# A change to a kernel

A Trainium2 kernel in raw Bass. Each change is traced through the code before it is run; then its result is given, and at the end why.

## The inputs

From the reference program:

~~~python
kernel_name = 'mk_xattn_seq_d2_seqx_r2_2a613f'
~~~

The reference program's inputs, by name, type and shape:

~~~text
x: float32 [2, 2048, 512]
ctx_1024: float32 [2, 77, 512]
mask_BxSxS2_ik0: int32 [2, 2048, 77]
L0_xattn_Wq: float32 [512, 512]
L0_xattn_bq: float32 [512]
L0_xattn_Wk: float32 [512, 512]
L0_xattn_bk: float32 [512]
L0_xattn_Wv: float32 [512, 512]
L0_xattn_bv: float32 [512]
L1_xattn_W_qkv: float32 [1536, 512]
L1_xattn_b_qkv: float32 [1536]
L1_xattn_W_o: float32 [512, 512]
L1_xattn_b_o: float32 [512]
L1_xattn_ln_gamma: float32 [512]
L1_xattn_ln_beta: float32 [512]
~~~

## The kernel

This version passes the check below. Parts that the changes do not touch are left out, as marked.

~~~python
from contextlib import ExitStack
import concourse.bass as bass
from concourse import mybir
F32 = mybir.dt.float32
F32R = mybir.dt.float32r
I32 = mybir.dt.int32
ALU = mybir.AluOpType
ACT = mybir.ActivationFunctionType
AX_X = mybir.AxisListType.X
BATCH, SEQ, DIM, KEYS = 2, 2048, 512, 77
HEADS = 16
HEAD_DIM = DIM // HEADS
P = 128
CH = DIM // P
GROUP_HEADS = P // HEAD_DIM
TILES = 4
BLOCK = TILES * P
BLOCKS = BATCH * SEQ // BLOCK
UNITS = BLOCKS * CH
GCOLS = GROUP_HEADS * KEYS
REST = HEAD_DIM
TAIL = KEYS - REST
AROWS = KEYS + TAIL
BROWS = KEYS + REST
QUERY = OUTPUT = 3 * CH + 2
NEG = -1000000000.0
# ... lines 27 to 33 stand in the diff
PADDED = PARTS * Q
LEFT = KEYS - (PARTS - 1) * Q
PAIRS = GROUP_HEADS // 2
HALVES = 2
CT = 2 * P
PV = 512 - P
SPREADS = 7
LAST = BLOCKS - 1
def xattn_kernel(nc, xT, x, mask, ctxT, w0k, w0q, w0v, w1q, w1k, w1v, w1o, cols, rows, out):
    with ExitStack() as ctx:
        def sb(name, shape, dt=F32, stack=ctx):
            return stack.enter_context(nc.sbuf_tensor(name, shape, dt))
        def sem(name):
            return ctx.enter_context(nc.semaphore(name))
        with ExitStack() as prep:
            raw1 = sb("raw1", [P, CH, DIM], F32, prep)
            raw3 = sb("raw3", [P, CH, DIM], F32, prep)
            ctxT_sb = sb("ctxT_sb", [P, CH, BATCH * KEYS], F32, prep)
            v1T = sb("v1T", [P, CH, BATCH * KEYS], F32, prep)
# ... lines 53 to 70 left out
        wo_h = sb("wo_h", [P, CH, DIM], F32R)
# ... lines 72 to 74 left out
        u_a = sb("u_a", [AROWS, BATCH, DIM], F32R)
        u_b = sb("u_b", [BROWS, BATCH, DIM], F32R)
# ... lines 77 to 79 left out
        v1 = sb("v1", [P, BATCH, PARTS, DIM])
        cols_sb = sb("cols_sb", [P, 6, CH])
        rows_sb = sb("rows_sb", [P, 2, DIM])
        bk1_scaled = sb("bk1_scaled", [P, CH])
        ident = sb("ident", [P, P])
# ... lines 85 to 91 left out
        m0 = sb("m0", [P, TILES, KEYS])
        stat0 = sb("stat0", [P, 3, TILES])
        p0_a = sb("p0_a", [AROWS, 2, BLOCK], F32R)
        p0_b = sb("p0_b", [BROWS, 2, BLOCK], F32R)
# ... lines 96 to 107 left out
        ps_q = ctx.enter_context(nc.psum_tensor("ps_q", [P, 512], F32))
        ps_hi = ctx.enter_context(nc.psum_tensor("ps_hi", [P, 2, 512], F32))
        ps_mid = ctx.enter_context(nc.psum_tensor("ps_mid", [P, 4, 512], F32))
        ps_out = ctx.enter_context(nc.psum_tensor("ps_out", [P, 512], F32))
        ps_s = [ps_mid[:, 0], ps_mid[:, 1], ps_hi[:, 0], ps_hi[:, 1]]
        ps_ab = ps_mid[:, 2:4]
        bank = [ps_q] + ps_s + [ps_mid[:, 2], ps_mid[:, 3], ps_out]
# ... lines 115 to 118 left out
        ld_w1k, ld_w1v, ld_w1o = sem("ld_w1k"), sem("ld_w1v"), sem("ld_w1o")
        ld_xT, ld_mask, ld_bo = sem("ld_xT"), sem("ld_mask"), sem("ld_bo")
# ... lines 121 to 123 left out
        u_stacked, v0_stacked, p0_stacked = [sem("u_stacked0"), sem("u_stacked1")], sem("v0_stacked"), sem("p0_stacked")
        v1_spread, pad_zero, half_done = sem("v1_spread"), sem("pad_zero"), sem("half_done")
        stored = [sem(f"stored{t}") for t in range(TILES)]
        mm_k0T, mm_a0, mm_c0, mm_v0T = sem("mm_k0T"), sem("mm_a0"), sem("mm_c0"), sem("mm_v0T")
        mm_v0, mm_u, mm_k1T, mm_v1T, mm_v1 = sem("mm_v0"), sem("mm_u"), sem("mm_k1T"), sem("mm_v1T"), sem("mm_v1")
        k0T_ready, v0T_ready, k1T_ready, v1T_ready = sem("k0T_ready"), sem("v0T_ready"), sem("k1T_ready"), sem("v1T_ready")
        wq_h_ready, wo_h_ready, u_h_ready = sem("wq_h_ready"), sem("wo_h_ready"), sem("u_h_ready")
        bk1_ready = sem("bk1_ready")
        a0_ready, c0_ready, bq0_ready, u_ready, v0o_ready = sem("a0_ready"), sem("c0_ready"), sem("bq0_ready"), sem("u_ready"), sem("v0o_ready")
        v0_h_ready, v0_ready = sem("v0_h_ready"), sem("v0_ready")
        v1_ready, wo_ready = sem("v1_ready"), sem("wo_ready")
        wq_ready, wq_l_ready, warm_ready = sem("wq_ready"), sem("wq_l_ready"), sem("warm_ready")
        ident_zero, ident_ready, const_ready = sem("ident_zero"), sem("ident_ready"), sem("const_ready")
        q_done, s_done, t_done, pv_done, out_done = sem("q_done"), sem("s_done"), sem("t_done"), sem("pv_done"), sem("out_done")
        l0_done, p0t_done = sem("l0_done"), sem("p0t_done")
        q_ready, exp_done, cth_ready = sem("q_ready"), sem("exp_done"), sem("cth_ready")
        xh_ready, exp0_done, p0h_ready, z_done = sem("xh_ready"), sem("exp0_done"), sem("p0h_ready"), sem("z_done")
        max_done, rcp_done = sem("max_done"), sem("rcp_done")
        ctl_ready, y_done, bn_done, nb_done = sem("ctl_ready"), sem("y_done"), sem("bn_done"), sem("nb_done")
# ... lines 143 to 147 left out
        add0_done, sel0_done, max0_done, sub0_done = sem("add0_done"), sem("sel0_done"), sem("max0_done"), sem("sub0_done")
        sum0_done, rcp0_done, prob0_done, p0l_ready = sem("sum0_done"), sem("rcp0_done"), sem("prob0_done"), sem("p0l_ready")
        prob_done, xl_ready = sem("prob_done"), sem("xl_ready")
        rs_done, gamma_done, beta_done = sem("rs_done"), sem("gamma_done"), sem("beta_done")
        def units(i, k):
            return TURN * i + k
# ... lines 154 to 157 left out
        def blocks(i, b):
            return 2 * i + b
        def wait(eng, semaphore, count):
            if not (type(count) is int and count <= 0):
                eng.wait_ge(semaphore, count)
# ... lines 163 to 166 left out
        def block_exists(i, b):
            return type(i) is not int or 0 <= b < BLOCKS
        def slot(r, n):
            return (n - r) % PARTS if r < PARTS else n
        def in_two(ap):
            return ap.rearrange("p (u i r) -> p i u r", i=2, r=Q)
        def two_banks(banks):
            return banks[:, :, 0:CT].rearrange("p i (u r) -> p i u r", r=Q)
        def in_four(ap):
# ... lines 176 to 185 stand in the diff
            return ap.bitcast(F32)
        def wide(ap, n):
            return ap.unsqueeze(2).to_broadcast([ap.shape[0], ap.shape[1], n])
        block = ctx.enter_context(nc.Block())
        @block.sync
        def _(sp):
            sp.dma_start(ctxT_sb[:], ctxT.rearrange("(c p) k -> p c k", p=P)).then_inc(ld_ctx, 16)
            for c in range(0, CH, 2):
                sp.dma_start(raw0[:, c], w0k.rearrange("(c p) e -> c p e", p=P)[c]).then_inc(ld_w0k[c], 16)
            for c in range(CH):
                sp.dma_start(raw1[:, c], w0q.rearrange("(c p) e -> c p e", p=P)[c]).then_inc(ld_w0q[c], 16)
            sp.dma_start(x_raw[:].rearrange("p c t -> p (c t)"), xT[0, 0]).then_inc(ld_xT, 16)
# ... lines 198 to 206 left out
            def next_x(i, b, first, last):
                if not block_exists(i, b + 1):
                    return
                j = i + (b + 1) // 2
                wait(sp, xl_ready, CH * blocks(i, b) + last)
                wait(sp, l0_done, blocks(i, b + 1))
                sp.dma_start(x_raw[:, first:last].rearrange("p c t -> p (c t)"),
                             xT[(b + 1) % 2, j, :, first * BLOCK:last * BLOCK]).then_inc(ld_xT, 16)
            def next_mask(i, b):
                if not block_exists(i, b + 1):
                    return
                j = i + (b + 1) // 2
                wait(sp, sel0_done, blocks(i, b + 1))
                sp.dma_start(mask_sb[:].rearrange("p t k -> p (t k)"), mask[(b + 1) % 2, j]).then_inc(ld_mask, 16)
# ... lines 221 to 232 left out
            def stack_weights(a, b, own, done, remaining, count):
                sp.wait_ge(remaining, count)
                move(a[KEYS:AROWS, own], rest[0:TAIL, own], done)
                move(b[KEYS:BROWS, own], rest[TAIL:KEYS, own], done)
            def stack_probs(i, b):
                if not block_exists(i, b):
                    return
                wait(sp, p0h_ready, blocks(i, b) + 1)
                move(p0_a[KEYS:AROWS, b % 2], p0_a[0:TAIL, b % 2], p0_stacked)
                move(p0_b[KEYS:BROWS, b % 2], p0_a[TAIL:KEYS, b % 2], p0_stacked)
# ... lines 243 to 251 left out
            def spread(to, n, frm, count):
                sp.dma_start(v1[to:to + count, :, n], v1[frm:frm + count, :, 0]).then_inc(v1_spread, 16)
            sp.wait_ge(v1_ready, BATCH)
# ... lines 255 to 257 left out
            spread(0, 2, 2 * Q, LEFT)
            spread(3 * Q, 0, 0, Q)
            spread(3 * Q, 1, Q, Q)
# ... lines 261 to 279 stand in the diff
                        load_rows(i, 0, t)
                if g == 3 and b == LAST - 1:
                    sp.wait_ge(xl_ready, CH * BLOCKS)
                    sp.wait_ge(xh_ready, CH * BLOCKS)
                    last_x = x[LAST % 2, TILES * (LAST // 2):TILES * (LAST // 2 + 1)]
# ... lines 285 to 290 left out
                if b > 1:
                    if g < 2:
                        load_rows(i, b - 1, g)
# ... lines 294 to 299 stand in the diff
                sp.wait_ge(last_beta_done, t + 1)
                sp.dma_start(out[LAST % 2, LAST // 2, t], last_y[:, t, :]).then_inc(stored[t], 16)
            store(0, LAST - 1, 1)
            store_last(0)
            store(0, LAST - 1, 2)
            store_last(1)
            store(0, LAST - 1, 3)
# ... lines 307 to 311 left out
        def _(pool):
# ... lines 313 to 342 left out
            def affine(i, b, t):
                if not block_exists(i, b):
                    return
                m = TILES * blocks(i, b) + t
                wait(pool, z_done, m + 1)
                nc.gpsimd.tensor_tensor(y[:, t], y[:, t], rows_sb[:, 0], ALU.mult).then_inc(gamma_done, 1)
                wait(pool, gamma_done, m + 1)
                nc.gpsimd.tensor_tensor(y[:, t], y[:, t], rows_sb[:, 1], ALU.add).then_inc(beta_done, 1)
# ... lines 351 to 353 left out
            def step(i, k):
# ... lines 355 to 380 left out
                if g == 3 and b < LAST:
                    affine(i, b - 1, 1)
                if k == 0:
                    for c in range(CH):
                        wo_rest(c)
# ... lines 386 to 393 stand in the diff
            pool.wait_ge(mm_k1T, 2)
            pool.wait_ge(v0o_ready, BATCH)
            nc.gpsimd.memset(prob[:].rearrange("p a t h k -> p (a t h) k")[:, :, KEYS:PADDED], 0.0).then_inc(pad_zero, 1)
            pool.wait_ge(const_ready, 1)
            for k in range(UNITS):
# ... lines 399 to 401 left out
        def _(act):
            act.dma_start(cols_sb[:].rearrange("p a c -> p (a c)"), cols).then_inc(ld_cols, 16)
            for c in range(1, CH, 2):
                act.dma_start(raw0[:, c], w0k.rearrange("(c p) e -> c p e", p=P)[c]).then_inc(ld_w0k[c], 16)
            def leave(banks, made, to, bias, ready, scale=1.0, first=0, last=CH):
                for c in range(first, last):
                    act.wait_ge(made, c // 2 + 1)
                    src = banks[c // 2][:, 0:2 * BATCH * KEYS].rearrange("p (e k) -> p e k", e=2)[:, c % 2]
                    nc.scalar.activation(to[:, c], src, ACT.Identity, bias=bias[:, c:c + 1], scale=scale).then_inc(ready, 1)
            def round_first_x():
                act.wait_ge(ld_xT, 16)
                for c in range(CH):
                    nc.scalar.activation(x_h[:, 0, c], x_raw[:, c], ACT.Copy).then_inc(xh_ready, 1)
            def exp0(i, b):
                if not block_exists(i, b):
                    return
                wait(act, sub0_done, blocks(i, b) + 1)
                nc.scalar.activation(m0[:], m0[:], ACT.Exp).then_inc(exp0_done, 1)
            def round_p0(i, b):
# ... lines 421 to 427 stand in the diff
                wait(act, q_done, units(i, k) + 1)
                nc.scalar.activation(q[:, k % 2], ps_q[:], ACT.Identity,
                                     bias=cols_sb[:, 3, k % CH:k % CH + 1]).then_inc(q_ready, 1)
            act.wait_ge(ld_cols, 16)
            nc.scalar.activation(bk1_scaled[:], cols_sb[:, 4], ACT.Copy, scale=SCALE).then_inc(bk1_ready, 1)
            for c in range(CH):
                act.wait_ge(mm_k0T, c + 1)
                nc.scalar.activation(k0T[:, c], bank[1 + c][:, 0:BATCH * KEYS], ACT.Identity,
                                     bias=cols_sb[:, 1, c:c + 1]).then_inc(k0T_ready, 1)
# ... lines 437 to 441 left out
            def round_u(b):
                act.wait_ge(mm_u, b + 1)
                nc.scalar.activation(u_a[0:KEYS, b], ps_out[0:KEYS, :], ACT.Copy).then_inc(u_h_ready, 1)
# ... lines 445 to 457 left out
            def exps(i, k, h):
# ... lines 459 to 466 left out
            def round_ct(i, k):
                if not unit_exists(i, k):
                    return
                wait(act, pv_done, units(i, k) + 1)
                nc.scalar.activation(rows_of_context(k, ct_h[:, k // CH % 2, k % CH]), banks_of_context(k), ACT.Copy).then_inc(cth_ready, 1)
            def round_x(i, b, first, last):
                if not block_exists(i, b):
                    return
                wait(act, ld_xT, 32 * blocks(i, b) + 16)
                wait(act, q_done, CH * blocks(i, b - 1))
                for c in range(first, last):
                    nc.scalar.activation(x_h[:, b % 2, c], x_raw[:, c], ACT.Copy).then_inc(xh_ready, 1)
            def normalise(i, b, t):
                if not block_exists(i, b):
                    return
# ... lines 482 to 498 stand in the diff
                    round_x(i, b + 1, 2, CH)
# ... lines 500 to 512 stand in the diff
                if g == 2 and b == LAST:
                    normalise(i, b - 1, 0)
                    normalise(i, b - 1, 1)
                if g == 3 and b < LAST:
# ... lines 517 to 526 stand in the diff
        def _(dve):
            def layer0_leave(i, b):
                if not block_exists(i, b):
                    return
                n = blocks(i, b)
                v = slice(b % 2 * KEYS, (b % 2 + 1) * KEYS)
                wait(dve, l0_done, n + 1)
                nc.vector.tensor_tensor(m0[:], ps_out[:, 0:TILES * KEYS].rearrange("p (t k) -> p t k", k=KEYS),
                                        c0[:, v].unsqueeze(1).to_broadcast([P, TILES, KEYS]), ALU.add).then_inc(add0_done, 1)
            def layer0_negative(i, b):
                if not block_exists(i, b):
                    return
                wait(dve, ld_mask, 16 * (blocks(i, b) + 1))
                nc.vector.tensor_scalar(n0[:], mask_sb[:], 0.0, NEG, ALU.is_equal, ALU.mult).then_inc(neg0_done, 1)
            def layer0_mask(i, b):
                if not block_exists(i, b):
                    return
                n = blocks(i, b)
                wait(dve, add0_done, n + 1)
                wait(dve, neg0_done, n + 1)
                nc.vector.scalar_tensor_tensor(out=m0[:], in0=n0[:], scalar=0.0, in1=m0[:],
                                               op0=ALU.is_equal, op1=ALU.mult).then_inc(kept0_done, 1)
            def layer0_select(i, b):
# ... lines 550 to 556 left out
            def layer0_shift(i, b):
                if not block_exists(i, b):
                    return
                n = blocks(i, b)
                wait(dve, max0_done, n + 1)
                nc.vector.tensor_tensor(m0[:], m0[:], wide(stat0[:, 0], KEYS), ALU.subtract).then_inc(sub0_done, 1)
            def layer0_probs(i, b):
                if not block_exists(i, b):
                    return
                n = blocks(i, b)
                wait(dve, exp0_done, n + 1)
                nc.vector.reduce_sum(stat0[:, 1], m0[:], AX_X).then_inc(sum0_done, 1)
                wait(dve, sum0_done, n + 1)
                nc.vector.reciprocal(stat0[:, 2], stat0[:, 1]).then_inc(rcp0_done, 1)
                wait(dve, rcp0_done, n + 1)
                nc.vector.tensor_tensor(m0[:], m0[:], wide(stat0[:, 2], KEYS), ALU.mult).then_inc(prob0_done, 1)
            def p0_rest(i, b):
# ... lines 574 to 580 stand in the diff
            dve.wait_ge(ld_cols, 16)
            nc.vector.tensor_copy(bq0_wide[:], wide(cols_sb[:, 0], P)).then_inc(bq0_ready, 1)
            for c in range(CH):
                dve.wait_ge(mm_a0, c + 1)
                nc.vector.tensor_copy(a0[:, c], (bank[5:8] + bank[0:1])[c][:, 0:BATCH * KEYS]).then_inc(a0_ready, 1)
            dve.wait_ge(mm_c0, 1)
            nc.vector.tensor_copy(c0[:], bank[1][:, 0:BATCH * KEYS]).then_inc(c0_ready, 1)
# ... lines 588 to 592 left out
            def u_rest(b):
                dve.wait_ge(u_h_ready, b + 1)
                if b == 1:
                    dve.wait_ge(v0_stacked, 32)
                nc.vector.tensor_tensor(rest[:, b], ps_out[0:KEYS, :], f32(u_a[0:KEYS, b]), ALU.subtract).then_inc(u_ready, 1)
            def u_again(b):
                nc.vector.tensor_copy(u_b[0:KEYS, b], f32(u_a[0:KEYS, b])).then_inc(u_copied, 1)
# ... lines 600 to 623 left out
            def largest(i, k, h):
                if not unit_exists(i, k):
                    return
                wait(dve, s_done, units(i, k) + 1)
                nc.vector.reduce_max(mx[:, k % 2, h], ps_s[h][:, 0:TILES * KEYS].rearrange("p (t k) -> p t k", k=KEYS),
                                     AX_X, negate=True).then_inc(max_done, 1)
# ... lines 630 to 639 left out
            def inverse_sums(i, k, h):
                if not unit_exists(i, k):
                    return
                wait(dve, exp_done, heads(i, k, h) + 1)
                nc.vector.reciprocal(rc[:, k % 2, h], sm[:, k % 2, h]).then_inc(rcp_done, 1)
            def ct_rest(i, k):
                if not unit_exists(i, k):
                    return
                wait(dve, cth_ready, units(i, k) + 1)
                nc.vector.tensor_tensor(rows_of_context(k, ct_l[:, k // CH % 2, k % CH]), banks_of_context(k),
                                        rows_of_context(k, f32(ct_h[:, k // CH % 2, k % CH])), ALU.subtract).then_inc(ctl_ready, 1)
            def residual(i, b, t):
                if not block_exists(i, b):
                    return
                m = TILES * blocks(i, b) + t
                wait(dve, out_done, m + 1)
                wait(dve, ld_x[t], 16 * (blocks(i, b) + 1))
                nc.vector.tensor_tensor(y[:, t], ps_out[:], y[:, t], ALU.add).then_inc(y_done, 1)
            def statistics(i, b, t):
                if not block_exists(i, b):
                    return
                m = TILES * blocks(i, b) + t
                wait(dve, y_done, m + 1)
                nc.vector.bn_stats(bn6[:, t], y[:, t]).then_inc(bn_done, 1)
            def variance(i, b, h):
# ... lines 665 to 667 left out
                for t in (2 * h, 2 * h + 1):
                    wait(dve, bn_done, TILES * blocks(i, b) + t + 1)
                    nc.vector.bn_aggr(mv[:, t], bn6[:, t]).then_inc(mv_done, 1)
                wait(dve, mv_done, 2 * (n + 1))
                nc.vector.tensor_scalar(ve[:, own], mv[:, own, 1], LN_EPS, None, ALU.add).then_inc(var_done, 1)
            def offset(i, b, h):
                if not block_exists(i, b):
                    return
                own = slice(2 * h, 2 * h + 2)
# ... lines 677 to 685 stand in the diff
                    residual(i, b - 1, 2)
# ... lines 687 to 694 stand in the diff
                    residual(i, b - 1, 1)
# ... lines 696 to 707 stand in the diff
                    layer0_shift(i, b + 1)
                if g == 2:
                    statistics(i, b - 1, 1)
                    variance(i, b - 1, 0)
                if g == 3:
# ... lines 713 to 728 stand in the diff
                if g == 1:
                    statistics(i, b - 1, 0)
                if g == 2:
                    layer0_probs(i, b + 1)
            def last_step():
                k = UNITS - 1
                residual(0, LAST - 1, 2)
# ... lines 736 to 758 stand in the diff
                    last_gamma(t)
                    last_beta(t)
            def last_residual(t):
                dve.wait_ge(last_open, t + 1)
                dve.wait_ge(ld_last, 16)
                nc.vector.tensor_tensor(last_out[t][:], last_out[t][:], last_y[:, t], ALU.add).then_inc(last_added, 1)
            def last_statistics(t):
                dve.wait_ge(out_done, TILES * LAST + t + 1)
                nc.vector.bn_stats(bn6[:, t], last_out[t][:]).then_inc(bn_done, 1)
            def last_moments(t):
                dve.wait_ge(bn_done, TILES * LAST + t + 1)
                nc.vector.bn_aggr(last_mv[:, t], bn6[:, t]).then_inc(last_mv_done, 1)
                dve.wait_ge(last_mv_done, t + 1)
                nc.vector.tensor_scalar(last_ve[:, t:t + 1], last_mv[:, t, 1:2], LN_EPS, None, ALU.add).then_inc(last_ve_done, 1)
            def last_gamma(t):
                nc.vector.scalar_tensor_tensor(out=last_y[:, t], in0=last_out[t], scalar=last_mv[:, t, 0:1],
                                               in1=rows_sb[:, 0], op0=ALU.subtract, op1=ALU.mult).then_inc(last_gamma_done, 1)
            def last_beta(t):
                dve.wait_ge(last_rs_done, t + 1)
# ... lines 778 to 784 stand in the diff
        def _(pe):
            def project(banks, weights, moving, made, loaded, first=0, last=CH):
                for e in range(first, last):
                    if e % 2 == 0:
                        pe.wait_ge(loaded[e // 2], 16)
                    for c in range(CH):
                        mm = nc.tensor.matmul(banks[e // 2][:, (e % 2) * BATCH * KEYS:(e % 2 + 1) * BATCH * KEYS],
                                              weights[:, c, e * P:(e + 1) * P], moving[:, c],
                                              start=(c == 0), stop=(c == CH - 1))
                    if e % 2:
                        mm.then_inc(made, 1)
            def project_by_rows(banks, weights, moving, made, loaded, ready=None):
                for c in range(CH):
# ... lines 798 to 800 left out
                    for e in range(CH):
                        mm = nc.tensor.matmul(banks[e][:, 0:BATCH * KEYS], weights[:, c, e * P:(e + 1) * P], moving[:, c],
                                              start=(c == 0), stop=(c == CH - 1))
                        if c == CH - 1:
                            mm.then_inc(made, 1)
            def to_rows(to, src, b, made):
# ... lines 807 to 835 stand in the diff
                    return
                b, g = k // CH, k % CH
                own = slice(g * P, (g + 1) * P)
                if first == 0:
                    wait(pe, q_ready, units(i, k))
                if k == CH and first <= 3 * CH < last:
                    pe.wait_ge(u_stacked[1], 32)
                    pe.wait_ge(u_copied, 2)
                for m in range(first, last):
# ... lines 845 to 854 left out
                    else:
                        if g == 0 and m == 3 * CH:
                            wait(pe, p0_stacked, 32 * (blocks(i, b) + 1))
                            wait(pe, p0l_ready, blocks(i, b) + 1)
                        w, v = ((u_a[:, b % 2, own], p0_a[:, b % 2]), (u_b[:, b % 2, own], p0_b[:, b % 2]))[m - 3 * CH]
                    mm = nc.tensor.matmul(ps_q[:], w, v, start=(m == 0), stop=(m == QUERY - 1))
                if last == QUERY:
                    mm.then_inc(q_done, 1)
            def scores(i, k):
                if not unit_exists(i, k):
                    return
# ... lines 866 to 872 stand in the diff
                            rows_of = slice(h * HEAD_DIM, (h + 1) * HEAD_DIM)
                            mm = nc.tensor.matmul(ps_s[h][r:r + P // 2, t * KEYS:(t + 1) * KEYS],
                                                  q[rows_of, k % 2, t * P + r:t * P + r + P // 2],
                                                  k1T[rows_of, g, b % 2 * KEYS:(b % 2 + 1) * KEYS], start=True, stop=True)
                mm.then_inc(s_done, 1)
            def context_tile(i, k, to, r, n):
# ... lines 879 to 881 left out
                for h in range(GROUP_HEADS):
                    own = slice(g * P + h * HEAD_DIM, g * P + (h + 1) * HEAD_DIM)
                    mm = nc.tensor.matmul(to[h * HEAD_DIM:(h + 1) * HEAD_DIM], v1[keys, b % 2, slot(r, n), own], pt[keys, h, n],
                                          start=(n == 0), stop=(n == PARTS - 1))
                return mm
            def context(i, k):
                if not unit_exists(i, k):
                    return
                b, g = k // CH, k % CH
# ... lines 891 to 910 stand in the diff
                        mm = context_tile(0, k, to, 2 * half + side, n)
                mm.then_inc((half_done, pv_done)[half], 1)
            def stacked_values(b, own):
                return (p0_a[:, b % 2, own], v0_a[:, b % 2]), (p0_b[:, b % 2, own], v0_b[:, b % 2])
            def output(i, b, first, last):
                if not block_exists(i, b) or is_last(i, b):
                    return
                for n in range(first, last):
                    t, m = divmod(n, OUTPUT)
                    own = slice(t * P, (t + 1) * P)
                    if m == 0:
                        wait(pe, y_done, TILES * blocks(i, b) + t)
# ... lines 923 to 931 left out
                    mm = nc.tensor.matmul(ps_out[:], w, v, start=(m == 0), stop=(m == OUTPUT - 1))
                    if m == OUTPUT - 1:
                        mm.then_inc(out_done, 1)
            def last_output(t, first, last):
# ... lines 936 to 938 left out
                else:
                    wait(pe, last_added, t + 1)
                    wait(pe, ctl_ready, CH * LAST + (last - 3) // 3 + 1)
                for m in range(first, last):
                    if m < 2:
                        w, v = stacked_values(LAST, own)[m]
                    else:
                        c = (m - 2) // 3
                        w, v = part3(ct_h[:, LAST % 2, c, own], ct_l[:, LAST % 2, c, own], wo_h[:, c], wo_l[:, c])[(m - 2) % 3]
                    mm = nc.tensor.matmul(last_out[t][:], w, v, start=(m == 0), stop=(m in (1, OUTPUT - 1)), skip_group_check=True)
                if first == 0:
                    mm.then_inc(last_open, 1)
                if last == OUTPUT:
                    mm.then_inc(out_done, 1)
# ... lines 953 to 970 stand in the diff
                last_output(2, 2, OUTPUT)
                last_output(3, 2, OUTPUT)
            zeros = m0[:].rearrange("p t k -> p (t k)")[:, 0:P]
# ... lines 974 to 977 left out
            project_by_rows(bank[1:5], raw0, ctxT_sb, mm_k0T, ld_w0k)
            project_by_rows(bank[5:8] + bank[0:1], raw1, k0T, mm_a0, ld_w0q, k0T_ready)
            pe.wait_ge(bq0_ready, 1)
            for c in range(CH):
                mm = nc.tensor.matmul(bank[1][:, 0:BATCH * KEYS], bq0_wide[:, c], k0T[:, c], start=(c == 0), stop=(c == CH - 1))
# ... lines 983 to 987 left out
            def fold(b, first, last):
                for c in range(first, last):
                    mm = nc.tensor.matmul(ps_out[0:KEYS, :], v0T[:, c, b * KEYS:(b + 1) * KEYS], raw2[:, c],
                                          start=(c == 0), stop=(c == CH - 1))
                if last == CH:
                    mm.then_inc(mm_u, 1)
# ... lines 994 to 1003 left out
            for v in range(BATCH):
                to_rows(bank[3 + v], v0T, v, mm_v0)
            project(bank[1:3], raw0, ctxT_sb, mm_k1T, [ld_w1k, ld_w1k], 1, CH)
            pe.wait_ge(u_stacked[0], 32)
            pe.wait_ge(u_copied, 1)
            query(0, 0, 3 * CH, QUERY)
            pe.wait_ge(u_ready, 1)
# ... lines 1011 to 1045 stand in the diff
                elif g == 2:
                    part(0)
                    query(i, k + 1, 0, 12)
                    context(i, k - 1)
                    query(i, k + 1, 12, QUERY)
                    part(1)
                else:
                    part(0)
                    transpose0(i, b + 1)
                    query(i, k + 1, 0, 5)
# ... lines 1056 to 1064 stand in the diff
    import numpy as np
    import concourse.bacc as bacc
    from concourse.bass_utils import run_bass_kernel_spmd
    def arr(name):
# ... lines 1069 to 1091 left out
~~~

## The check

Each version is built for the chip and then run in the instruction-level simulator with its race detector on. The run must end, and the outputs must be finite and agree with the reference within bounds. A version can fail by a data race, a semaphore race, a deadlock, NaN or inf, wrong values, a read of memory that it has not written, or a refusal by the build. The simulator fills memory that was never written with NaN and refuses most reads of bytes that still belong to an earlier tile. The race detector takes semaphore waits and drains, with what follows from them, as order. Queue order serves between TensorE's matmuls and transposes, except in the row-tile case below; on another engine it does not order a compute instruction's write after an earlier compute instruction's read, whatever the distance. It also counts as data races, when nothing orders them, two engines on one PSUM bank and 32-partition quadrant, reads included; two matmuls from different row tiles of one tiling mode into one bank and quadrant; and two Pool instructions in which different Q7 cores both read or both write the same 16 partitions, the cores being counted from each operand's start partition. A wait on an engine's compute instruction covers its earlier compute instructions. Most reads of SBUF or PSUM bytes last written under another tensor's name are refused, padding included.

## Change 1, to the kernel above

~~~diff
--- before.py
+++ after.py
@@ -27,7 +27,8 @@
 LN_EPS = 1e-05
 SCALE = 1.0 / float(HEAD_DIM) ** 0.5
 TURN = 2 * CH
-OUT_AT = {0: (0, 6), 1: (6, 14, 24), 2: (24, 28, 42), 3: (42, 44, 50, 56)}
+OUT_AT = {0: (0, 6), 1: (6, 14, 24), 2: (24, 28, 42), 3: (42, 44, 50, 52, 56)}
+OUT_LAST = {0: (0, 4, 11), 1: (11, 14, 26), 2: (26, 28, 42)}
 WARM = 8
 Q = 32
 PARTS = 3
@@ -176,10 +177,16 @@
             return ap.rearrange("p (t i r) -> p i t r", t=TILES, r=Q)
         def four_banks(banks):
             return banks[:, :, PV:512].rearrange("p i (t r) -> p i t r", r=Q)
+        def halved(k):
+            return k < CH - 1 or k >= UNITS - 2
+        def halved_ahead(k):
+            return k if k < CH - 1 else CH - 1 + k - (UNITS - 2)
         def rows_of_context(k, ap):
-            return in_two(ap) if k >= UNITS - 2 else in_four(ap)
+            return in_two(ap) if halved(k) else in_four(ap)
         def banks_of_context(k):
-            return two_banks(ps_ab) if k >= UNITS - 2 else four_banks(ps_mid)
+            return two_banks(ps_ab) if halved(k) else four_banks(ps_mid)
+        def banks_of_p0(b):
+            return ps_ab[0:KEYS, :, CT:2 * CT] if b == 1 else ps_ab[0:KEYS, :, 0:CT]
         def part3(a_h, a_l, b_h, b_l):
             return ((a_h, b_h), (a_l, b_h), (a_h, b_l))
         def f32(ap):
@@ -261,19 +268,22 @@
             spread(3 * Q, 2, 2 * Q, LEFT)
             def step(i, k):
                 g, b = k % CH, k // CH
+                if k == 2:
+                    next_x(i, b + 1, 0, 2)
+                    stack_weights(u_a, u_b, slice(1, 2), u_stacked[1], u_ready, 2)
+                    stack_probs(i, b + 1)
                 if g == 3:
+                    next_x(i, b + 1, 2, CH)
+                if g == 3 and b > 0:
                     stack_probs(i, b + 1)
-                if k == 1:
-                    stack_weights(u_a, u_b, slice(1, 2), u_stacked[1], u_ready, 2)
+                if g == 3:
+                    next_mask(i, b + 1)
                 if k == 3:
                     sp.wait_ge(mm_u, BATCH)
                     sp.wait_ge(wq_ready, 2)
                     sp.wait_ge(wq_l_ready, 2)
                     load_rows(i, 0, 0)
                 if g == 3:
-                    next_x(i, b + 1, 0, 2)
-                    next_x(i, b + 1, 2, CH)
-                    next_mask(i, b + 1)
                     store(i, b - 1, 0)
                 if k == 4:
                     for t in range(1, TILES):
@@ -294,6 +304,8 @@
                     if g == 2:
                         load_rows(i, b - 1, 2)
                         load_rows(i, b - 1, 3)
+                if g == 2 and b > 0:
+                    next_x(i, b + 1, 0, 2)
             for k in range(UNITS):
                 step(0, k)
             def store_last(t):
@@ -386,8 +398,8 @@
             def last_step():
                 root(0, LAST - 1, 1)
                 affine(0, LAST - 1, 2)
+                affine(0, LAST - 1, 3)
                 last_root(0)
-                affine(0, LAST - 1, 3)
                 last_root(1)
                 last_root(2)
                 last_root(3)
@@ -421,7 +433,7 @@
                 if not block_exists(i, b):
                     return
                 wait(act, p0t_done, blocks(i, b) + 1)
-                nc.scalar.activation(p0_a[0:KEYS, b % 2].rearrange("p (i n) -> p i n", i=2), ps_ab[0:KEYS, :, 0:CT], ACT.Copy).then_inc(p0h_ready, 1)
+                nc.scalar.activation(p0_a[0:KEYS, b % 2].rearrange("p (i n) -> p i n", i=2), banks_of_p0(b), ACT.Copy).then_inc(p0h_ready, 1)
             def round_q(i, k):
                 if not unit_exists(i, k):
                     return
@@ -482,17 +494,29 @@
                 wait(act, nb_done, 2 * blocks(i, b) + t // 2 + 1)
                 nc.scalar.activation(y[:, t], y[:, t], ACT.Identity, bias=nb[:, t:t + 1],
                                      scale=rs[:, t:t + 1]).then_inc(z_done, 1)
+            def first_step(k):
+                for h in range(GROUP_HEADS):
+                    exps(0, k, h)
+                if k == 0:
+                    for v in range(BATCH):
+                        act.wait_ge(mm_v1, v + 1)
+                        nc.scalar.activation(v1[0:KEYS, v, 0], bank[5 + v][0:KEYS, :], ACT.Copy).then_inc(v1_ready, 1)
+                round_q(0, k + 1)
+                if k == 1:
+                    exp0(0, 1)
+                    round_x(0, 1, 0, CH)
+                if k == 2:
+                    round_u(1)
+                    round_p0(0, 1)
+                round_ct(0, k - 1)
             def step(i, k):
                 g, b = k % CH, k // CH
                 if g == 3:
                     round_p0(i, b + 1)
                 for h in range(GROUP_HEADS):
                     exps(i, k, h)
-                if k == 0:
-                    leave(bank[5:7], mm_v1T, v1T, cols_sb[:, 5], v1T_ready)
-                if k == 1:
-                    round_u(1)
-                round_ct(i, k - 1)
+                if k < UNITS - 1:
+                    round_ct(i, k - 1)
                 if g == 1:
                     round_x(i, b + 1, 0, 2)
                 if g == 2:
@@ -500,13 +524,6 @@
                 round_q(i, k + 1)
                 if g == 1:
                     exp0(i, b + 1)
-                if k == 0:
-                    for v in range(BATCH):
-                        act.wait_ge(mm_v1, v + 1)
-                        nc.scalar.activation(v1[0:KEYS, v, 0], bank[5 + v][0:KEYS, :], ACT.Copy).then_inc(v1_ready, 1)
-                    act.wait_ge(ld_w1o, 16)
-                    for c in range(CH):
-                        nc.scalar.activation(wo_h[:, c], raw3[:, c], ACT.Copy).then_inc(wo_h_ready, 1)
                 if g == 0:
                     normalise(i, b - 2, 2)
                     normalise(i, b - 2, 3)
@@ -517,10 +534,13 @@
                     normalise(i, b - 1, 0)
                     normalise(i, b - 1, 1)
             def last_step():
+                round_ct(0, UNITS - 2)
+                normalise(0, LAST - 1, 2)
                 round_ct(0, UNITS - 1)
-                normalise(0, LAST - 1, 2)
                 normalise(0, LAST - 1, 3)
-            for k in range(UNITS):
+            for k in range(CH):
+                first_step(k)
+            for k in range(CH, UNITS):
                 step(0, k)
             last_step()
         @block.vector
@@ -574,7 +594,7 @@
                 if not block_exists(i, b):
                     return
                 wait(dve, p0h_ready, blocks(i, b) + 1)
-                nc.vector.tensor_tensor(p0_b[0:KEYS, b % 2].rearrange("p (i n) -> p i n", i=2), ps_ab[0:KEYS, :, 0:CT],
+                nc.vector.tensor_tensor(p0_b[0:KEYS, b % 2].rearrange("p (i n) -> p i n", i=2), banks_of_p0(b),
                                         f32(p0_a[0:KEYS, b % 2]).rearrange("p (i n) -> p i n", i=2),
                                         ALU.subtract).then_inc(p0l_ready, 1)
             nc.vector.memset(m0[:], 0.0).then_inc(warm_ready, 1)
@@ -677,9 +697,54 @@
                 wait(dve, rs_done, 2 * blocks(i, b) + h + 1)
                 nc.vector.scalar_tensor_tensor(out=nb[:, own], in0=mv[:, own, 0], scalar=-1.0, in1=rs[:, own],
                                                op0=ALU.mult, op1=ALU.mult).then_inc(nb_done, 1)
+            def values_leave(n):
+                dve.wait_ge(mm_v1T, n + 1)
+                src = bank[5 + n][:, 0:2 * BATCH * KEYS].rearrange("p (e k) -> p e k", e=2)
+                nc.vector.tensor_tensor(v1T[:, 2 * n:2 * n + 2], src, wide(cols_sb[:, 5, 2 * n:2 * n + 2], BATCH * KEYS),
+                                        ALU.add).then_inc(v1T_ready, 2)
+            def round_wo():
+                dve.wait_ge(ld_w1o, 16)
+                for c in range(CH):
+                    nc.vector.tensor_copy(wo_h[:, c], raw3[:, c]).then_inc(wo_h_ready, 1)
+            def first_step(k):
+                for h in range(GROUP_HEADS):
+                    largest(0, k, h)
+                inverse_sums(0, k, 0)
+                if k == 0:
+                    inverse_sums(0, k, 1)
+                    values_leave(0)
+                    values_leave(1)
+                    inverse_sums(0, k, 2)
+                    inverse_sums(0, k, 3)
+                    round_wo()
+                    layer0_negative(0, 1)
+                    transposes(0, k, 0)
+                    transposes(0, k, 1)
+                if k == 1:
+                    layer0_leave(0, 1)
+                    layer0_mask(0, 1)
+                    inverse_sums(0, k, 1)
+                    layer0_select(0, 1)
+                    inverse_sums(0, k, 2)
+                    layer0_shift(0, 1)
+                    inverse_sums(0, k, 3)
+                    layer0_probs(0, 1)
+                if k > 1:
+                    ct_rest(0, k - 2)
+                    transposes(0, k - 1, 0)
+                    inverse_sums(0, k, 1)
+                    transposes(0, k - 1, 1)
+                    inverse_sums(0, k, 2)
+                    inverse_sums(0, k, 3)
+                if k == 2:
+                    u_rest(1)
+                    p0_rest(0, 1)
+                    u_again(1)
+                if k == 3:
+                    transposes(0, k, 0)
             def step(i, k):
                 g, b = k % CH, k // CH
-                if g == 0:
+                if g == 0 and b < LAST:
                     residual(i, b - 2, 3)
                     statistics(i, b - 2, 3)
                 if g == 3:
@@ -687,8 +752,11 @@
                 for h in range(GROUP_HEADS):
                     largest(i, k, h)
                 inverse_sums(i, k, 0)
-                if k > CH:
-                    transposes(i, k - 1, 1)
+                if k == CH:
+                    ct_rest(i, k - 2)
+                transposes(i, k - 1, 1)
+                if g == 0 and b == LAST:
+                    residual(i, b - 2, 3)
                 if g == 1:
                     residual(i, b - 1, 0)
                 if g == 2:
@@ -696,12 +764,14 @@
                 if g == 3:
                     p0_rest(i, b + 1)
                 inverse_sums(i, k, 1)
+                if g == 0 and b == LAST:
+                    statistics(i, b - 2, 3)
                 if g == 0:
                     variance(i, b - 2, 1)
                 if g == 1:
                     layer0_select(i, b + 1)
                 inverse_sums(i, k, 2)
-                if g == 0 and k > 0:
+                if g == 0:
                     layer0_leave(i, b + 1)
                     offset(i, b - 2, 1)
                 if g == 1:
@@ -713,16 +783,11 @@
                     statistics(i, b - 1, 2)
                 inverse_sums(i, k, 3)
                 transposes(i, k, 0)
-                if k < CH:
-                    transposes(i, k, 1)
                 if g == 2:
                     offset(i, b - 1, 0)
-                if k == 1:
-                    u_rest(1)
-                    u_again(1)
                 ct_rest(i, k - 1)
-                if k == 0:
-                    layer0_leave(i, b + 1)
+                if k == UNITS - 2:
+                    transposes(i, k, 1)
                 if g == 0:
                     layer0_negative(i, b + 1)
                     layer0_mask(i, b + 1)
@@ -736,23 +801,22 @@
                 for h in range(GROUP_HEADS):
                     largest(0, k, h)
                 inverse_sums(0, k, 0)
-                transposes(0, k - 1, 1)
+                statistics(0, LAST - 1, 2)
                 inverse_sums(0, k, 1)
-                statistics(0, LAST - 1, 2)
+                residual(0, LAST - 1, 3)
+                inverse_sums(0, k, 2)
+                statistics(0, LAST - 1, 3)
+                variance(0, LAST - 1, 1)
+                inverse_sums(0, k, 3)
                 last_residual(0)
-                inverse_sums(0, k, 2)
-                last_residual(1)
-                inverse_sums(0, k, 3)
+                ct_rest(0, k - 1)
                 transposes(0, k, 0)
                 transposes(0, k, 1)
-                ct_rest(0, k - 1)
-                residual(0, LAST - 1, 3)
+                offset(0, LAST - 1, 1)
+                last_residual(1)
                 last_residual(2)
                 last_residual(3)
-                statistics(0, LAST - 1, 3)
-                variance(0, LAST - 1, 1)
                 ct_rest(0, k)
-                offset(0, LAST - 1, 1)
                 for t in range(TILES):
                     last_statistics(t)
                     last_moments(t)
@@ -778,7 +842,9 @@
                 dve.wait_ge(last_gamma_done, t + 1)
                 nc.vector.scalar_tensor_tensor(out=last_y[:, t], in0=last_y[:, t], scalar=last_rs[:, t:t + 1],
                                                in1=rows_sb[:, 1], op0=ALU.mult, op1=ALU.add).then_inc(last_beta_done, 1)
-            for k in range(UNITS - 1):
+            for k in range(CH):
+                first_step(k)
+            for k in range(CH, UNITS - 1):
                 step(0, k)
             last_step()
         @block.tensor
@@ -807,29 +873,34 @@
                 for e in range(CH):
                     mm = nc.tensor.transpose(to[0:KEYS, e * P:(e + 1) * P], src[:, e, b * KEYS:(b + 1) * KEYS], ident[:])
                 mm.then_inc(made, 1)
-            def layer0(i, b):
-                if not block_exists(i, b):
-                    return
-                wait(pe, ld_xT, 32 * blocks(i, b) + 16)
-                wait(pe, add0_done, blocks(i, b))
-                wait(pe, y_done, TILES * blocks(i, b - 2))
-                if b == 1:
-                    pe.wait_ge(u_ready, 1)
-                for t in range(TILES):
+            def layer0(i, b, first=0, last=TILES):
+                if not block_exists(i, b):
+                    return
+                if first == 0:
+                    wait(pe, ld_xT, 32 * blocks(i, b) + 16)
+                    wait(pe, add0_done, blocks(i, b))
+                    wait(pe, y_done, TILES * blocks(i, b - 2))
+                    if b == 1:
+                        pe.wait_ge(u_ready, 1)
+                for t in range(first, last):
                     for c in range(CH):
                         for r in range(0, P, HEAD_DIM):
                             mm = nc.tensor.matmul(ps_out[r:r + HEAD_DIM, t * KEYS:(t + 1) * KEYS],
                                                   x_raw[:, c, t * P + r:t * P + r + HEAD_DIM],
                                                   a0[:, c, b % 2 * KEYS:(b % 2 + 1) * KEYS],
                                                   start=(c == 0), stop=(c == CH - 1))
-                mm.then_inc(l0_done, 1)
+                if last == TILES:
+                    mm.then_inc(l0_done, 1)
             def transpose0(i, b):
                 if not block_exists(i, b):
                     return
                 wait(pe, prob0_done, blocks(i, b) + 1)
-                wait(pe, ctl_ready, CH * blocks(i, b) - 2)
+                if b == 1:
+                    pe.wait_ge(v1_ready, BATCH)
+                else:
+                    wait(pe, ctl_ready, CH * blocks(i, b) - 2)
                 for t in range(TILES):
-                    mm = nc.tensor.transpose(ps_ab[0:KEYS, t // 2, t % 2 * P:(t % 2 + 1) * P], m0[:, t], ident[:])
+                    mm = nc.tensor.transpose(banks_of_p0(b)[:, t // 2, t % 2 * P:(t % 2 + 1) * P], m0[:, t], ident[:])
                 mm.then_inc(p0t_done, 1)
             def query(i, k, first, last):
                 if not unit_exists(i, k):
@@ -866,7 +937,8 @@
                 b, g = k // CH, k % CH
                 wait(pe, q_ready, units(i, k) + 1)
                 wait(pe, exp_done, heads(i, k, 0))
-                wait(pe, ctl_ready, units(i, k - 1))
+                if k > CH:
+                    wait(pe, ctl_ready, units(i, k - 1))
                 for t in range(TILES):
                     for r in range(0, P, P // 2):
                         for h in range(GROUP_HEADS):
@@ -891,20 +963,20 @@
                 wait(pe, t_done, pairs(i, k, PAIRS))
                 wait(pe, ctl_ready, units(i, k))
                 wait(pe, exp_done, heads(i, k + 1, 2))
-                if k == 0:
-                    pe.wait_ge(v1_spread, 16 * SPREADS)
                 if g == 2 and block_exists(i, b + 1):
                     wait(pe, p0l_ready, blocks(i, b + 1) + 1)
                 for n in range(PARTS):
                     for r in range(P // Q):
                         mm = context_tile(i, k, four_banks(ps_mid)[:, r], r, n)
                 mm.then_inc(pv_done, 1)
-            def last_context(k, half):
+            def context_half(k, half):
                 if half == 0:
                     pe.wait_ge(t_done, pairs(0, k, PAIRS))
-                    pe.wait_ge(ctl_ready, units(0, k))
+                    wait(pe, ctl_ready, units(0, k))
+                    if k == 0:
+                        pe.wait_ge(v1_spread, 16 * SPREADS)
                 else:
-                    pe.wait_ge(half_done, k - (UNITS - 2) + 1)
+                    pe.wait_ge(half_done, halved_ahead(k) + 1)
                 for n in range(PARTS):
                     for side in range(2):
                         to = two_banks(ps_ab)[:, side].rearrange("p (t j) r -> p j t r", j=HALVES)[:, half]
@@ -953,18 +1025,17 @@
             def last_step():
                 k = UNITS - 1
                 scores(0, k)
-                output(0, LAST - 1, 42, 50)
+                output(0, LAST - 1, 42, 56)
+                context_half(k - 1, 0)
                 last_output(0, 0, 2)
-                output(0, LAST - 1, 50, 56)
+                context_half(k - 1, 1)
                 last_output(1, 0, 2)
-                last_context(k - 1, 0)
                 last_output(2, 0, 2)
-                last_context(k - 1, 1)
                 last_output(3, 0, 2)
                 last_output(0, 2, 8)
-                last_context(k, 0)
+                context_half(k, 0)
                 last_output(0, 8, 11)
-                last_context(k, 1)
+                context_half(k, 1)
                 last_output(1, 2, 8)
                 last_output(0, 11, OUTPUT)
                 last_output(1, 8, OUTPUT)
@@ -1011,35 +1082,56 @@
             project(bank[5:7], raw1, ctxT_sb, mm_v1T, [ld_w1v, ld_w1v], 0, 1)
             pe.wait_ge(k1T_ready, CH)
             pe.wait_ge(v0o_ready, BATCH)
+            def first_step(k):
+                scores(0, k)
+                if k == 0:
+                    project(bank[5:7], raw1, ctxT_sb, mm_v1T, [ld_w1v, ld_w1v], 1, CH)
+                    query(0, k + 1, 0, 8)
+                    pe.wait_ge(v1T_ready, CH)
+                    for v in range(BATCH):
+                        to_rows(bank[5 + v], v1T, v, mm_v1)
+                    query(0, k + 1, 8, QUERY)
+                    layer0(0, 1, 0, 2)
+                if k == 1:
+                    layer0(0, 1, 2, TILES)
+                    query(0, k + 1, 0, QUERY)
+                    pe.wait_ge(add0_done, 2)
+                    fold(1, 0, 2)
+                if k == 2:
+                    fold(1, 2, CH)
+                    transpose0(0, 1)
+                    query(0, k + 1, 0, QUERY)
+                if k == 3:
+                    query(0, k + 1, 0, QUERY)
+                if k > 0:
+                    context_half(k - 1, 0)
+                    context_half(k - 1, 1)
             def step(i, k):
                 g, b = k % CH, k // CH
+                at = OUT_LAST if b == LAST else OUT_AT
                 def part(n):
-                    output(i, b - 1, OUT_AT[g][n], OUT_AT[g][n + 1])
+                    output(i, b - 1, at[g][n], at[g][n + 1])
                 if k == CH:
                     pe.wait_ge(v0_stacked, 32)
                     pe.wait_ge(v0_copied, BATCH)
                     pe.wait_ge(wo_ready, CH)
                 scores(i, k)
-                if k == 0:
-                    project(bank[5:7], raw1, ctxT_sb, mm_v1T, [ld_w1v, ld_w1v], 1, CH)
-                    query(i, k + 1, 0, QUERY)
-                    pe.wait_ge(v1T_ready, CH)
-                    for v in range(BATCH):
-                        to_rows(bank[5 + v], v1T, v, mm_v1)
-                    layer0(i, b + 1)
-                elif g == 0:
+                if g == 0 and b < LAST:
                     query(i, k + 1, 0, 7)
                     layer0(i, b + 1)
                     query(i, k + 1, 7, 12)
                     context(i, k - 1)
                     query(i, k + 1, 12, QUERY)
                     part(0)
+                elif g == 0:
+                    query(i, k + 1, 0, 12)
+                    part(0)
+                    context(i, k - 1)
+                    query(i, k + 1, 12, QUERY)
+                    part(1)
                 elif g == 1:
                     part(0)
                     query(i, k + 1, 0, 10)
-                    if k == 1:
-                        pe.wait_ge(add0_done, 2)
-                        fold(1, 0, CH)
                     context(i, k - 1)
                     query(i, k + 1, 10, QUERY)
                     part(1)
@@ -1056,9 +1148,13 @@
                     part(1)
                     query(i, k + 1, 5, 9)
                     context(i, k - 1)
-                    query(i, k + 1, 9, QUERY)
+                    query(i, k + 1, 9, 12)
                     part(2)
-            for k in range(UNITS - 1):
+                    query(i, k + 1, 12, QUERY)
+                    part(3)
+            for k in range(CH):
+                first_step(k)
+            for k in range(CH, UNITS - 1):
                 step(0, k)
             last_step()
 def kernel(**inputs):
~~~

### Trace

1. Hunks in order.
- `OUT_AT[3]` gains 52; new `OUT_LAST`.
- `halved(k)` adds k=0,1,2 (context in `ps_ab` columns 0:256); `banks_of_p0(1)` uses columns 256:512.
- SP: `next_x`, `stack_weights(u,1)`, `stack_probs(1)` move to k=2; `ld_xT`, `u_ready`, `p0_stacked`.
- Pool: `affine(6,3)` before `last_root(0)`.
- ACT: `round_p0` source; `first_step`; `leave(v1T)` and `wo_h` rounding removed; `last_step` reordered.
- DVE: `p0_rest` source; `values_leave`, `round_wo`, `first_step`; step and `last_step` reordered.
- PE: `layer0` split; `transpose0(1)` waits `v1_ready`; `scores` drops its `ctl_ready` wait for k≤4; `context_half`; `first_step`; output parts.

2. Constants and banks. CH=4, TURN=8, UNITS=32, LAST=7, QUERY=OUTPUT=14. With i=0, `units(0,k)=k` and `blocks(0,b)=b`. `ps_s[0..1]`=`ps_mid` 0,1; `ps_ab`=`ps_mid` 2,3=`bank[5]`,`bank[6]`. `halved_ahead`: k=0,1,2 give 0,1,2; k=30,31 give 3,4, so `half_done` waits run 1..5 over five first halves.

3. Output coverage. Block b-1<6 runs 0-6, 6-24, 24-42, 42-56 with four parts at g=3. Block 6 runs 0-4-11, 11-14-26, 26-28-42, then `output(…,42,56)`. Both cover all 56 matmuls. `query` at g=3 covers 0-5-9-12-14.

4. `ps_ab` at k=0. Are the new DVE reads ordered?
- `values_leave(n)` waits `mm_v1T` n+1 and adds 2, so `v1T_ready` reaches 4=CH before `to_rows` overwrites banks 5,6.
- ACT reads them after `mm_v1`. It then runs `round_q(1)`, and `scores(1)` waits `q_ready` 2. That wait covers ACT's earlier instructions, so `context_half(0,0)` follows the v1 copies.
- The operand has one PSUM input and writes fp32 to SBUF, which is legal. `round_wo` waits `ld_w1o` 16 before reading `raw3`.

5. Dropped `ctl_ready` wait in `scores`. Does a scores write meet an unread context? Units 0-2 occupy only banks 5,6, which scores never write. Unit 3 uses four banks and is issued after `scores(4)`. `scores(5)` waits `ctl_ready` 4, raised by `ct_rest(3)` at the end of DVE step 4. `context(3)` waits `ctl_ready` 3, from `ct_rest(2)` at k==CH, and `p0l_ready` is already covered. The drop leaves no gap for the scores writes.

6. `context_half(1,0)` waits `ctl_ready` 1. DVE `first_step(2)` runs `ct_rest(0)` after `largest(2)`, which needs only `scores(2)`. `cth_ready` 1 comes from ACT `first_step(1)`, after `round_x(0,1)`, whose `ld_xT` wait is step 9. `t_done` for unit 1 comes in DVE k=2, and of unit 2's own counts `exps(2)` need only `max_done`. No cycle forms. `context_half(2,0)` waits `ctl_ready` 2 and unit 2's transposes, both in DVE k=3.

7. `transpose0(0,1)` writes banks 5,6 columns 256:512, all on partitions 0:77. Readers of unit 0's context use columns 0:256 of the same banks and quadrants. The Trainium skill, PSUM — Partial Sum Buffer, states that two engines on one bank and quadrant collide even at disjoint columns. What orders them?
- The PE waits are `prob0_done` 2 and `v1_ready` 2 only; the `ctl_ready` wait is replaced for b==1.
- PE order at k=2: `scores(2)`, `fold(1,2,4)`, `transpose0`. `scores(2)` waits `q_ready` 3, from `round_q(2)`, and `exp_done` for unit 1.
- In ACT `first_step(1)`, `round_q(0,2)` comes before `exp0`, `round_x` and `round_ct(0,0)`. The `q_ready` wait therefore does not cover `round_ct(0)`.
- `prob0_done` 2 comes from `layer0_probs(0,1)` at the end of DVE k=1. It waits `exp0_done` 2, and `exp0` precedes `round_ct(0,0)` on ACT, so that wait does not cover it either.
- In reverse, `round_ct(0,0)` waits only `pv_done` 1, from `context_half(0,1)` at the end of PE k=1, before the transposes.
- DVE `ct_rest(0)` waits `cth_ready` 1 and `s_done` 3, both independent of `transpose0`, and PE does not wait on it until `context_half(1,0)`.
- No printed wait orders the PE write against ACT's `round_ct(0)` or DVE's `ct_rest(0)` on banks 5,6. After `exp0`, ACT runs four copies and then `round_ct(0)`, while DVE runs three operations and releases the PE, so the two accesses also lie close in time. This is a bank conflict.

8. A second overlap on the same banks. `context_half(1,0)` writes columns 0:256 after waiting `t_done`, `ctl_ready` 1 and, through `query(3)`, `q_ready` 3.
- ACT `round_p0(1)` follows `round_q(3)` and `round_u(1)` and reads columns 256:512 after `p0t_done` 2. DVE `p0_rest(1)` comes at the end of DVE k=2, after unit 1's transposes.
- `context_half` has no `p0l_ready` wait, unlike `context` at g==2. Neither reader is ordered against the PE write.
- ACT `round_ct(1)` waits `pv_done` 2 only, and DVE `p0_rest(1)` waits `p0h_ready` 2. Both read banks 5,6 on different engines with no order between them. These are further conflicts of the same kind.

9. SP `ld_xT` counts. The prologue load gives 16; lines 243-251 are left out, so the first load of block 1 is not visible. Waits are `32*b+16`: 48 for b=1.
- `next_x(i,b+1,…)` loads block b+2. At k=2 it loads block 2 first half, waiting `xl_ready` 4·1+2 and `l0_done` 2. At k=3 it loads the second half.
- Block 1's loads therefore sit in the omitted prologue, and counts per block stay at two loads. The order of increments is unchanged.

10. SP k=2 `stack_weights` waits `u_ready` 2. `u_rest(1)` needs `u_h_ready` 2, from ACT k=2, after `mm_u` 2 from `fold(1,2,4)` at PE k=2. The Pool lines raising `xl_ready` are left out. `ps_out` is reused by `fold(1,0,2)` after `add0_done` 2, and `layer0(0,2)` at k=4 follows `query(4)`, which waits `u_copied` 2. That reuse is closed.

11. The last step is reordered across four engines. `round_ct(30)` waits `pv_done` 31, which PE issues after `output(…,42,56)`. That output needs `y_done` from `residual(6,2)`, first in DVE's last step. The definition of `last_out` is left out, so its banks cannot be traced. This region lies far later than k=2.

12. Weighing. The counts, coverage and new operands hold, and no printed cycle appears. The first fault is step 7: `transpose0(0,1)` writes `ps_ab` with nothing ordering it against `round_ct(0,0)` and `ct_rest(0,0)`. This gap holds on every schedule, and the step 8 pairs follow directly. The forecast is a data race by PSUM bank conflict on `ps_mid` banks 2 and 3.

Verdict before the run: it fails with a data race (chance of passing: 7 in 100).

### Result

The version failed with a data race.

~~~text
PsumBankConflict: PSUM bank conflict (core 0): PE WRITE(ps_mid) and the earlier Activation READ(ps_mid) both use PSUM bank 5, partitions 0-31, and nothing orders them: the earlier instruction is Activation instruction #72 and engine PE is only synchronized with Activation instructions through #67.
Prior Instruction I-894 : ACT Activation wait:S[pv_done]>=1 out=[dt.float32r@ct_h_set:[[4096, 128], [32, 2], [64, 8], [1, 32]]] in=[dt.float32@ps_mid_set+1024:[[2048, 128], [512, 2], [1, 256]], 0, 1, 0] func=ActivationFunctionType.Copy  update:S[cth_ready]++1
Current Instruction I-3657 :  PE Matmult wait:S[v1_ready]>=2 out=[dt.float32@ps_mid_set+1280:[[2048, 77], [1, 128]]] in=[dt.float32@ident_set:[[128, 128], [1, 128]], dt.float32@m0_set:[[308, 128], [1, 77]]] start_tensor_calc=True stop_tensor_calc=True is_transpose=True tile_size=(128, 128) tile_position=(0, 0) 
~~~

## Trying a fix

Step 7 found it: Matmult I-3657, transpose0(0,1) behind v1_ready>=2, writes bank 5 unordered against Activation I-894, round_ct(0,0), instruction #72 where PE has reached only #67. Step 8's pairs, context_half(1,0) against round_p0(0,1) and p0_rest(0,1), need their own wait.

~~~diff
--- before.py
+++ after.py
@@ -898,4 +898,5 @@
                 if b == 1:
                     pe.wait_ge(v1_ready, BATCH)
+                    pe.wait_ge(ctl_ready, 1)
                 else:
                     wait(pe, ctl_ready, CH * blocks(i, b) - 2)
@@ -976,4 +977,6 @@
                     if k == 0:
                         pe.wait_ge(v1_spread, 16 * SPREADS)
+                    if k == 1:
+                        pe.wait_ge(p0l_ready, 2)
                 else:
                     pe.wait_ge(half_done, halved_ahead(k) + 1)
~~~

ctl_ready 1 follows ct_rest(0,0), itself behind round_ct(0,0); p0l_ready 2 follows both readers of block 1's transposes and, through pv_done, keeps round_ct(0,1) behind them. Neither wait closes a printed cycle: ct_rest(0,0) needs only scores(2), and query(0,3) precedes context_half(1,0). Left-out waits, the storage freed from prep and the last step's banks may hide a second fault, so passing is likely but not sure. Chance of passing: 77 in 100.

The patched version passed the check.

The pass confirms that the two waits together suffice in the simulator; the patched version was not run on a chip. Neither was tested alone, so the `p0l_ready` wait is not proven necessary by a run. The patch cures the fault: the overlap of PE writes with ACT and DVE reads that it takes away is the one that the bank rule forbids. The second wait could equally stand in `first_step`. The forecast's "needs only scores(2)" is false: `ct_rest` also has `wait(dve, cth_ready, units(i, k) + 1)`.

## Why change 1 failed

The Trainium skill, PSUM — Partial Sum Buffer, gives the rule: two engines on one bank and 32-partition quadrant at the same time collide, even at different addresses. Before the change, `scores(0, 3)` waited for `ctl_ready` 2, and `wait(pe, ctl_ready, CH * blocks(i, b) - 2)`, with the value 2, stood in `transpose0(0, 1)`, at k=3, so the PE wrote there only after the contexts of units 0 and 1 had been read.

By that page a chip raises `PSUM_COLLISION` and readers mostly get wrong data when the accesses overlap (not run).

The trace in hindsight. Step 7 decided it: neither `q_ready` 3 nor `prob0_done` 2 covers `round_ct(0, 0)`, and its count of four copies after `exp0` fits #67 to #72.

The message names only the ACT read. The `ct_rest(0, 0)` pair of step 7 and the step 8 pairs were not reported by any run, though the patched version's waits order them all. Step 6's "`exps(2)` need only `max_done`" and step 9's placing of block 1's loads rested on left-out lines; steps 9, 10 and 11 flagged theirs, step 6 did not. The patched version shows no hang there in the simulator.

To carry over. When a change packs two uses into different columns of one PSUM bank, or replaces a wait before a TensorE write to it, list every PE, ACT and DVE access to that bank and quadrant, reads included. For each pair on two engines, check that waits, directly or through a third engine, put the later access after the earlier one; a wait that reaches a compute instruction at or after the earlier access in its engine's order does so.
